# Spatial-gated layer, two local attention layers, rotary attention and slot mixture

A Trainium2 kernel in Tile, and a series of changes to it. Each change is traced through the code, then its result is given.

A first phase normalises x, projects it into Z and applies two Toeplitz products with a gate, leaving a result per batch in the DRAM tile s0d; a setup phase then prepares weights in the const pool. The main phase writes four generators per batch: two passes of layer (windowed attention and a gated feed-forward), second (global attention and the final output) and moe (slot routing). A heap keyed by a planned time picks which generator is traced next, so each yield fixes how the streams interleave in code order. All streams share the SBUF pool wkB and the PSUM pool psB, where a wkB tag, built from a name and the stream's sid, owns the number of slots in nbufs (two if not listed), and a psB tag, a plain name, the number in npsum. Tile's dependency tracking orders engines and DMAs, and a slot passes to the next tile of its tag when all accesses of the earlier one are done.

## The inputs

The reference program's inputs, by name, type and shape:

~~~text
L0_attn_x: float32 [16, 512, 128]
L0_attn_w_in: float32 [256, 128]
L0_attn_b_in: float32 [256]
L0_attn_w_a: float32 [128, 1, 32]
L0_attn_b_a: float32 [128]
L0_attn_w_b: float32 [128, 1, 32]
L0_attn_b_b: float32 [128]
L0_attn_w_out: float32 [128, 256]
L0_attn_b_out: float32 [128]
L0_ffn_wqkv: float32 [2, 128, 1536]
L0_ffn_q_scale: float32 [2, 64]
L0_ffn_k_scale: float32 [2, 64]
L0_ffn_wo: float32 [2, 512, 128]
L0_ffn_ln_g: float32 [2, 128]
L0_ffn_ln_b: float32 [2, 128]
L0_ffn_w1: float32 [2, 128, 682]
L0_ffn_b1: float32 [2, 682]
L0_ffn_w2: float32 [2, 341, 128]
L0_ffn_b2: float32 [2, 128]
L1_attn_Wq: float32 [128, 128]
L1_attn_bq: float32 [128]
L1_attn_Wk: float32 [128, 128]
L1_attn_bk: float32 [128]
L1_attn_Wv: float32 [128, 128]
L1_attn_bv: float32 [128]
L1_attn_Wo: float32 [128, 128]
L1_attn_bo: float32 [128]
L1_ffn_gamma_x: float32 [128]
L1_ffn_gamma_slot: float32 [128]
L1_ffn_slot_embeds: float32 [8, 64, 128]
L1_ffn_w1: float32 [128, 512]
L1_ffn_w2: float32 [512, 128]
~~~

## The kernel

This version passes the check below.

~~~python
from contextlib import ExitStack
import numpy as np
import concourse.bass as bass
import concourse.tile as tile
from concourse import mybir
from concourse.masks import make_identity
F32 = mybir.dt.float32
F32R = mybir.dt.float32r
BF = mybir.dt.bfloat16
AF = mybir.ActivationFunctionType
ALU = mybir.AluOpType
AX = mybir.AxisListType
PSUM = bass.MemoryType.PSUM
DRAM = bass.MemoryType.DRAM
T = 512
D = 128
NW = 6
WS = 96
HID = 341
CH = [(0, 128), (128, 128), (256, 85)]
BIG = 1.0e30
ISQ8 = 1.0 / float(np.sqrt(8.0))
SQ128 = float(np.sqrt(128.0))
DBG = False
LTOT = 96.0
ATOT = 133.0
MTOT = 33.0
PLAN = [("L0", 0.0, 0.98), ("L0b", 1.03, 0.98), ("L1", 2.06, 0.98), ("M", 2.16, 0.8)]
def tables():
    f = np.float32
    half = np.arange(0, 64, 2, dtype=f)
    inv = f(1.0) / f(10000.0) ** (half / f(64))
    t = np.arange(T, dtype=f)
    fr = t[:, None] * inv[None, :]
    base = (half + f(0.4 * 64)) / f(1.4 * 64)
    power = (t - f(T // 2)) / f(32.0)
    sc = base[None, :] ** power[:, None]
    cos, sin = np.cos(fr), np.sin(fr)
    rot = np.stack(
        [
            np.concatenate([cos * sc, cos * sc], 1),
            np.concatenate([-sin * sc, sin * sc], 1),
            np.concatenate([cos / sc, cos / sc], 1),
            np.concatenate([-sin / sc, sin / sc], 1),
        ]
    ).astype(f)
    theta = f(10000.0) ** (-np.arange(0, 8, 2, dtype=f) / f(8))
    fr = t[:, None] * theta[None, :]
    rm = np.concatenate([np.cos(fr), np.sin(fr)], 1).astype(f)
    c, s = rm[:, ::2], rm[:, 1::2]
    rope = np.stack(
        [
            np.concatenate([c, s], 1),
            np.concatenate([-s, c], 1),
            np.concatenate([-c, -s], 1),
            np.concatenate([s, -c], 1),
        ]
    ).astype(f)
    tau = np.arange(64)[:, None]
    kap = np.arange(128)[None, :]
    ok = (kap >= tau) & (kap <= tau + 64)
    m = np.where(ok, 0.0, -BIG).astype(f)
    m0 = np.where(ok & (kap >= 64), 0.0, -BIG).astype(f)
    mask = np.zeros((128, 4, 128), f)
    for p in range(4):
        mask[:64, p] = m0 if p == 0 else m
        mask[64:, p] = m
    return rot, rope, mask.reshape(128, 512)
def bc_row(ap, parts):
    return ap.rearrange("(o d) -> o d", o=1).to_broadcast([parts, ap.shape[0]])
def body(ctx, tc, a):
    nc = tc.nc
    NB = a["x"].shape[0]
    V, S, G, PE = nc.vector, nc.scalar, nc.gpsimd, nc.tensor
    dma = nc.sync.dma_start
    bcp = NW * NB
    const = ctx.enter_context(tc.tile_pool(name="const", bufs=1))
    dram = ctx.enter_context(tc.tile_pool(name="dram", bufs=1, space=DRAM))
    psA = ExitStack()
    pools = [psA.enter_context(tc.tile_pool(name="psA", bufs=4, space=PSUM))]
    def pst(par, nm):
        return pools[0].tile([128, 512], F32, tag=f"ps{par}", name=nm)
    s0d = dram.tile([NB, T, D], F32, name="s0d")
    ident = const.tile([128, 128], F32, name="ident")
    make_identity(nc, ident)
    identb = const.tile([128, 128], BF, name="identb")
    V.tensor_copy(identb, ident)
    mhalf = const.tile([128, 16], F32, name="mhalf")
    G.memset(mhalf, -0.5)
    def layer_stats(pool, src, par, nm):
        st = pool.tile([128, 4, 6], F32, tag=f"st{par}", name=f"st{nm}")
        mv = pool.tile([128, 4, 2], F32, tag=f"mv{par}", name=f"mv{nm}")
        for p in range(4):
            V.bn_stats(st[:, p, :], src[:, p, :])
            V.bn_aggr(mv[:, p, :], st[:, p, :])
        ve = pool.tile([128, 4], F32, tag=f"ve{par}", name=f"ve{nm}")
        V.tensor_scalar(ve, mv[:, :, 1], 1e-5, None, ALU.add)
        rs = pool.tile([128, 4], F32, tag=f"rs{par}", name=f"rs{nm}")
        G.tensor_tensor(rs, ve, mhalf[:, 0:4], ALU.pow)
        return mv, rs
    def normalise(dst, src, mv, rs):
        for p in range(4):
            V.tensor_scalar(dst[:, p, :], src[:, p, :], mv[:, p, 0:1], rs[:, p : p + 1], ALU.subtract, ALU.mult)
    def transpose4(dst, src, par, nm, eng):
        pt = pst(par, nm)
        for p in range(4):
            PE.transpose(pt[:, p * 128 : p * 128 + 128], src(p), ident)
        eng(dst, pt)
    with ExitStack() as st:
        big = st.enter_context(tc.tile_pool(name="big", bufs=1))
        wk = st.enter_context(tc.tile_pool(name="wk", bufs=2))
        winT = big.tile([128, 256], F32, name="winT")
        dma(out=winT, in_=a["w_inT"])
        binb = big.tile([128, 256], F32, name="binb")
        dma(out=binb, in_=bc_row(a["b_in"], 128))
        bab = big.tile([bcp, 2, 128], F32, name="bab")
        dma(out=bab[:, 0, :], in_=bc_row(a["b_a"], bcp))
        dma(out=bab[:, 1, :], in_=bc_row(a["b_b"], bcp))
        woutT = big.tile([128, 2, 128], F32, name="woutT")
        dma(out=woutT, in_=a["w_outT"].rearrange("(k c) h -> c k h", k=2))
        V.tensor_scalar(woutT, woutT, 0.5, None, ALU.mult)
        boutb = big.tile([bcp, 128], F32, name="boutb")
        dma(out=boutb, in_=bc_row(a["b_out"], bcp))
        Z = big.tile([128, 256, WS], F32, name="Z")
        xnTs = []
        for i in range(2):
            t = big.tile([128, 32 + T + 64], F32, name=f"xnTp{i}")
            V.memset(t, 0.0)
            xnTs.append(t)
        for b in range(NB):
            par = b % 2
            xt = wk.tile([128, 4, 128], F32, tag="xA", name=f"xA{b}")
            dma(out=xt, in_=a["x"][b].rearrange("(n p) d -> p n d", p=128))
            mv, rs = layer_stats(wk, xt, 0, f"A{b}")
            xn = wk.tile([128, 4, 128], F32, tag="xnA", name=f"xnA{b}")
            normalise(xn, xt, mv, rs)
            xnT = xnTs[par]
            transpose4(xnT[:, 32 : 32 + T], lambda p: xn[:, p, :], par, f"ptA{b}", S.copy)
            for w2 in range(NW // 2):
                pz = pst(par, f"pz{b}_{w2}")
                for i in range(2):
                    w = w2 * 2 + i
                    PE.matmul(pz[:, i * 256 : i * 256 + 256], xnT[:, WS * w : WS * w + 128], winT, start=True, stop=True)
                V.tensor_tensor(
                    Z[:, :, :bcp].rearrange("r c (w b) -> r w c b", b=NB)[:, 2 * w2 : 2 * w2 + 2, :, b],
                    pz.rearrange("r (w c) -> r w c", w=2),
                    binb[:, None, :].to_broadcast([128, 2, 256]),
                    ALU.add,
                )
        G.memset(Z[0:32, :, 0:NB], 0.0)
        for g in range(26):
            c0 = 5 * g
            n = min(5, 128 - c0)
            tp = wk.tile([128, 2, 5, WS], F32, tag="toep", name=f"toep{g}", bufs=3)
            res = []
            for k, nm in enumerate(("wpad_a", "wpad_b")):
                w = a[nm]
                src = bass.AP(w.tensor, w.offset + c0 * 224, [[1, 128], [224, n], [1, WS]])
                dma(out=tp[:, k, :n, :], in_=src)
                pc = pst(k, f"pc{g}_{k}")
                for j in range(n):
                    PE.matmul(pc[:bcp, j * WS : (j + 1) * WS], Z[:, 128 * k + c0 + j, :bcp], tp[:, k, j, :], start=True, stop=True)
                cv = wk.tile([bcp, 5, WS], F32, tag=f"cv{k}", name=f"cv{g}_{k}")
                V.tensor_tensor(
                    cv[:, :n, :],
                    pc[:bcp, : n * WS].rearrange("p (c t) -> p c t", t=WS),
                    bab[:, k, c0 : c0 + n, None].to_broadcast([bcp, n, WS]),
                    ALU.add,
                )
                th = wk.tile([bcp, 5, WS], F32, tag=f"th{k}", name=f"th{g}_{k}")
                S.activation(th[:, :n, :], cv[:, :n, :], AF.Tanh, scale=0.5)
                res.append((cv, th))
            for k in range(2):
                V.scalar_tensor_tensor(
                    Z[:bcp, 128 * k + c0 : 128 * k + c0 + n, :],
                    res[1 - k][1][:, :n, :], 1.0, res[k][0][:, :n, :], ALU.add, ALU.mult,
                )
        for q in range(WS // 4):
            yt = wk.tile([128, 4, 2, bcp], F32, tag="yt", name=f"yt{q}")
            for h2 in range(2):
                pt = pst(h2, f"py{q}_{h2}")
                ptv = pt[:, : 4 * bcp].rearrange("c (i k w) -> c i k w", i=2, k=2)
                for i in range(2):
                    for k in range(2):
                        PE.transpose(ptv[:, i, k, :], Z[:bcp, 128 * k : 128 * k + 128, 4 * q + 2 * h2 + i], ident[:bcp, :bcp])
                S.copy(yt[:, 2 * h2 : 2 * h2 + 2], ptv)
            po = pst(q % 2, f"po{q}")
            for i in range(4):
                for k in range(2):
                    PE.matmul(po[:bcp, i * 128 : i * 128 + 128], yt[:, 3 - i, k, :], woutT[:, k, :], start=(k == 0), stop=(k == 1))
            so = wk.tile([bcp, 4, 128], F32, tag="so", name=f"so{q}")
            V.tensor_tensor(so, po[:bcp].rearrange("p (i d) -> p i d", i=4), boutb[:, None, :].to_broadcast([bcp, 4, 128]), ALU.add)
            t0 = 92 - 4 * q
            for w in range(NW):
                if WS * w + t0 < T:
                    dma(out=s0d[:, WS * w + t0 : WS * w + t0 + 4, :], in_=so[w * NB : (w + 1) * NB])
    wo = const.tile([128, 2, 4, 128], F32, name="wo")
    w1h = const.tile([128, 2, 2 * HID], F32R, name="w1h")
    w1l = const.tile([128, 2, 2 * HID], F32R, name="w1l")
    w2 = const.tile([128, 2, 3, 128], F32, name="w2")
    b1 = const.tile([128, 2, 2, 3], F32, name="b1")
    rot = const.tile([128, 2, 2, 4, 2, 64], F32, name="rot")
    maskb = const.tile([128, 512], BF, name="maskb")
    rope = const.tile([128, 4, 4, 8], F32, name="rope")
    wl1 = const.tile([128, 384], F32, name="wl1")
    bl1 = const.tile([128, 384], F32, name="bl1")
    wol1 = const.tile([128, 128], F32, name="wol1")
    bol1 = const.tile([128, 128], F32, name="bol1")
    wf1 = const.tile([128, 512], F32, name="wf1")
    wf2 = const.tile([128, 4, 128], F32, name="wf2")
    seh = const.tile([128, 512], F32R, name="seh")
    sel = const.tile([128, 512], F32R, name="sel")
    wqd = dram.tile([2, 4, 128, 2, 384], F32R, name="wqd")
    ones2 = const.tile([128, 128], F32R, name="ones2")
    with ExitStack() as st:
        sp = st.enter_context(tc.tile_pool(name="setup", bufs=1))
        onesf = sp.tile([128, 128], F32, name="onesf")
        V.memset(onesf, 1.0)
        V.tensor_copy(ones2, onesf)
        for l in range(2):
            wq = sp.tile([128, 1536], F32, name="wq", tag="wq")
            dma(out=wq, in_=a["wqkv"][l])
            wqh = sp.tile([128, 1536], F32R, name="wqh", tag="wqh")
            V.tensor_copy(wqh, wq)
            wql = sp.tile([128, 1536], F32R, name="wql", tag="wql")
            V.tensor_tensor(wql, wq, wqh.bitcast(F32), ALU.subtract)
            for k, t in enumerate((wqh, wql)):
                dma(out=wqd[l].rearrange("c p k n -> k p c n")[k].bitcast(F32), in_=t.bitcast(F32).rearrange("p (c n) -> p c n", c=4))
            dma(out=wo[:, l], in_=a["wo"][l].rearrange("(c p) d -> p c d", p=128))
            w1 = sp.tile([128, 2 * HID], F32, name="w1", tag="w1")
            dma(out=w1, in_=a["w1"][l])
            for j, (r, n) in enumerate(CH):
                dma(out=w2[:n, l, j, :], in_=a["w2"][l, r : r + n, :])
                for k in range(2):
                    dma(out=b1[:n, l, k, j : j + 1], in_=a["b1"][l, k * HID + r : k * HID + r + n].rearrange("(p o) -> p o", o=1))
            dma(out=w2[85:86, l, 2, :], in_=a["b2"][l : l + 1, :])
            lgb = sp.tile([128, 2], F32, name=f"lgb{l}")
            dma(out=lgb[:, 0:1], in_=a["ln_g"][l].rearrange("(p o) -> p o", o=1))
            dma(out=lgb[:, 1:2], in_=a["ln_b"][l].rearrange("(p o) -> p o", o=1))
            for k in range(2):
                for j, (r, n) in enumerate(CH):
                    pb = pst(j % 2, f"pb{l}{k}{j}")
                    PE.matmul(pb[:n, 0:1], w1[:, k * HID + r : k * HID + r + n], lgb[:, 1:2], start=True, stop=True)
                    V.tensor_tensor(b1[:n, l, k, j : j + 1], b1[:n, l, k, j : j + 1], pb[:n, 0:1], ALU.add)
            V.tensor_scalar(w1, w1, lgb[:, 0:1], None, ALU.mult)
            V.tensor_copy(w1h[:, l, :], w1)
            V.tensor_tensor(w1l[:, l, :], w1, w1h[:, l, :].bitcast(F32), ALU.subtract)
            qkb = sp.tile([128, 2, 64], F32, name=f"qkb{l}")
            dma(out=qkb[:, 0, :], in_=bc_row(a["q_scale"][l], 128))
            dma(out=qkb[:, 1, :], in_=bc_row(a["k_scale"][l], 128))
            V.tensor_scalar(qkb[:, 0, :], qkb[:, 0, :], 8.0, None, ALU.mult)
            qks = sp.tile([128, 2, 64], F32, name=f"qks{l}")
            V.tensor_copy(qks[:, :, 0:32], qkb[:, :, 32:64])
            V.tensor_copy(qks[:, :, 32:64], qkb[:, :, 0:32])
            for i in range(4):
                rt = sp.tile([128, 4, 64], F32, name=f"rt{l}{i}", tag="rt", bufs=2)
                dma(out=rt, in_=a["rot"][i].rearrange("(n p) d -> p n d", p=128))
                sc = (qks if i % 2 else qkb)[:, i // 2, :]
                V.tensor_tensor(rot[:, l, i % 2, :, i // 2, :], rt, sc[:, None, :].to_broadcast([128, 4, 64]), ALU.mult)
        mf = sp.tile([128, 512], F32, name="mf")
        dma(out=mf, in_=a["mask"])
        V.tensor_copy(maskb, mf)
        for i in range(4):
            dma(out=rope[:, i], in_=a["rope"][i].rearrange("(n p) d -> p n d", p=128))
        for i, nm in enumerate("qkv"):
            dma(out=wl1[:, i * 128 : i * 128 + 128], in_=a[f"W{nm}T"])
            dma(out=bl1[:, i * 128 : i * 128 + 128], in_=bc_row(a[f"b{nm}"], 128))
        dma(out=wol1, in_=a["WoT"])
        dma(out=bol1, in_=bc_row(a["bo"], 128))
        dma(out=wf1, in_=a["wf1"])
        dma(out=wf2, in_=a["wf2"].rearrange("(j p) d -> p j d", p=128))
        gx = sp.tile([128, 2], F32, name="gx")
        dma(out=gx[:, 0:1], in_=a["gamma_x"].rearrange("(p o) -> p o", o=1))
        dma(out=gx[:, 1:2], in_=a["gamma_slot"].rearrange("(p o) -> p o", o=1))
        V.tensor_scalar(wf1, wf1, gx[:, 0:1], None, ALU.mult)
        gg = sp.tile([128, 1], F32, name="gg")
        V.tensor_tensor(gg, gx[:, 0:1], gx[:, 1:2], ALU.mult)
        se = sp.tile([128, 4, 128], F32, name="se")
        dma(out=se, in_=a["slots"].rearrange("(n p) d -> p n d", p=128))
        sq = sp.tile([128, 4, 128], F32, name="sesq")
        ss = sp.tile([128, 4], F32, name="sess")
        for p in range(4):
            S.activation(sq[:, p, :], se[:, p, :], AF.Square, accum_out=ss[:, p : p + 1])
        V.tensor_scalar(ss, ss, 1e-24, None, ALU.max)
        sr = sp.tile([128, 4], F32, name="sesr")
        G.tensor_tensor(sr, ss, mhalf[:, 0:4], ALU.pow)
        V.tensor_scalar(sr, sr, SQ128, None, ALU.mult)
        for p in range(4):
            V.tensor_scalar(se[:, p, :], se[:, p, :], sr[:, p : p + 1], None, ALU.mult)
        seT = sp.tile([128, 512], F32, name="seT")
        transpose4(seT, lambda p: se[:, p, :], 0, "pse", lambda d, s: V.tensor_scalar(d, s, gg, None, ALU.mult))
        V.tensor_copy(seh, seT)
        V.tensor_tensor(sel, seT, seh.bitcast(F32), ALU.subtract)
    psA.close()
    pools[0] = ctx.enter_context(tc.tile_pool(name="psB", bufs=1, space=PSUM))
    wk = ctx.enter_context(tc.tile_pool(name="wkB", bufs=2))
    pers = ctx.enter_context(tc.tile_pool(name="pers", bufs=1))
    Vt = pers.tile([128, 4, 17, 16], F32, name="Vt")
    G.memset(Vt, 1.0)
    scr = dram.tile([2, 2, 16, 4, 8, 512], F32R, name="scr")
    nbufs = {
        "s0": 5, "q0": 4, "B0": 2, "h0": 2, "hT0": 2, "wq0": 2, "rt0": 2, "kT0": 4, "qT0": 4, "vs0": 4, "v0": 4, "y0": 5, "xi0": 3,
        "sa": 5, "QSa": 1, "KSa": 1, "qka": 2, "xTa": 1, "s1a": 1, "x1a": 1, "ona": 1,
        "sb": 2, "Db": 1, "Cb": 1, "xrb": 1, "xTb": 1, "slb": 1,
    }
    npsum = {"pq": 1, "sc": 2, "tr": 2, "s": 2, "pv": 1}
    ow = wk.tile([128, 512], F32, tag="sa", name="ow", bufs=nbufs["sa"])
    V.memset(ow, 1.0)
    for i in range(2):
        for k in range(2):
            dma(out=scr[i, k, :, 3].bitcast(F32), in_=ow)
    cnt = [0]
    def mk(sid, b, dflt):
        def tl(shape, tag, dt=F32):
            cnt[0] += 1
            tg = f"{tag}{sid}"
            return wk.tile(shape, dt, tag=tg, name=f"{tag}{sid}_{b}_{cnt[0]}", bufs=nbufs.get(tg, 2))
        def pt_(nm, tag=dflt):
            cnt[0] += 1
            return pools[0].tile([128, 512], F32, tag=tag, name=f"{nm}{sid}_{b}_{cnt[0]}", bufs=npsum[tag])
        def quad(src, nm, tag=dflt):
            pt = pt_(nm, tag)
            for p in range(4):
                PE.transpose(pt[:, p * 128 : p * 128 + 128], src(p), ident)
            return pt
        def split(pt, tag):
            t = tl([128, 2, 512], tag, F32R)
            S.copy(t[:, 0, :], pt)
            V.tensor_tensor(t[:, 1, :], pt, t[:, 0, :].bitcast(F32), ALU.subtract)
            return t
        return tl, pt_, quad, split
    def mm3(out, lh, ll, rh, rl, start=True, stop=True):
        PE.matmul(out, lh, rh, start=start, stop=False)
        PE.matmul(out, lh, rl, start=False, stop=False)
        PE.matmul(out, ll, rh, start=False, stop=stop)
    def load_x(tl, b, tag):
        x = tl([128, 4, 128], tag)
        dma(out=x, in_=a["x"][b].rearrange("(n p) d -> p n d", p=128))
        return x
    def layer(b, l, box):
        tl, pt_, quad, split = mk("0", b, "tr")
        if l == 0:
            xf = load_x(tl, b, "xi")
            mv, rs = layer_stats(wk, xf, "_0", f"B{b}")
            normalise(xf, xf, mv, rs)
            box[b] = xf
        xf = box[b]
        def shift(src):
            h = tl([128, 4, 128], "h")
            dma(out=h[:, :, 0:64], in_=src[:, :, 0:64])
            dma(out=h[1:128, :, 64:128], in_=src[0:127, :, 64:128])
            dma(out=h[0:1, 1:4, 64:128], in_=src[127:128, 0:3, 64:128])
            G.memset(h[0:1, 0, 64:128], 0.0)
            return h
        h = shift(xf)
        yield 4
        hT = split(quad(lambda p: h[:, p, :], "hT"), "hT")
        oT = tl([128, 4, 512], "B")
        yield 2
        def proj(c):
            wq = tl([128, 2, 384], "wq", F32R)
            G.dma_start(out=wq, in_=wqd[l, c])
            ss = tl([128, 4, 4], "ss")
            rt = tl([128, 4, 4, 64], "rt")
            v = tl([128, 4, 2, 65], "v")
            G.memset(v[:, :, :, 64:65], 1.0)
            for p in range(4):
                pq = pt_("pq", "pq")
                cs = slice(p * 128, p * 128 + 128)
                mm3(pq[:, 0:384], hT[:, 0, cs], hT[:, 1, cs], wq[:, 0, :], wq[:, 1, :])
                q3 = pq[:, 0:256].rearrange("t (g d) -> t g d", g=4)
                sq = tl([128, 4, 64], "q")
                S.activation(sq, q3, AF.Square)
                S.copy(v[:, p, :, 0:64], pq[:, 256:384].rearrange("t (h d) -> t h d", h=2))
                t1 = tl([128, 2, 2, 64], "q")
                V.tensor_tensor(
                    t1, pq[:, 0:256].rearrange("t (i h d) -> t i h d", i=2, h=2),
                    rot[:, l, 0, p, :, None, :].to_broadcast([128, 2, 2, 64]), ALU.mult,
                )
                t2 = tl([128, 2, 2, 2, 32], "q")
                V.tensor_tensor(
                    t2, pq[:, 0:256].rearrange("t (i h s d) -> t i h s d", i=2, h=2, s=2)[:, :, :, ::-1, :],
                    rot[:, l, 1, p].rearrange("t i (s d) -> t i s d", s=2)[:, :, None, :, :].to_broadcast([128, 2, 2, 2, 32]), ALU.mult,
                )
                V.tensor_reduce(ss[:, p, :], sq, AX.X, ALU.add)
                G.tensor_tensor(
                    rt[:, p].rearrange("t g d -> t (g d)"), t1.rearrange("t i h d -> t (i h d)"),
                    t2.rearrange("t i h s d -> t (i h s d)"), ALU.add,
                )
                yield 1.3
            vs = tl([128, 4, 2, 65], "vs")
            G.memset(vs[0:64, 0], 0.0)
            dma(out=vs[0:64, 1:4], in_=v[64:128, 0:3])
            dma(out=vs[64:128], in_=v[0:64])
            ssf = ss.rearrange("t p g -> t (p g)")
            V.tensor_scalar(ssf, ssf, 1e-24, None, ALU.max)
            y = tl([128, 4, 4], "y")
            G.tensor_tensor(y.rearrange("t p g -> t (p g)"), ssf, mhalf, ALU.pow)
            G.tensor_tensor(rt[:, :, 2:4, :], rt[:, :, 2:4, :], y[:, :, 2:4, None].to_broadcast([128, 4, 2, 64]), ALU.mult)
            yield 1
            qT = tl([128, 512], "qT")
            S.copy(qT, quad(lambda p: rt[:, p, 0:2, :].rearrange("t g d -> t (g d)"), "qT"))
            yield 1
            kT = tl([128, 512], "kT")
            S.copy(kT, quad(lambda p: rt[:, p, 2:4, :].rearrange("t g d -> t (g d)"), "kT"))
            yield 1
            pj[c] = (qT, kT, v, vs, y)
        def attend(c):
            qT, kT, v, vs, y = pj.pop(c)
            o = tl([128, 4, 2, 64], "s")
            for hh in range(2):
                r0 = 64 * hh
                sc = pt_("sc", "sc")
                s4 = sc.rearrange("t (p k) -> t p k", p=4)
                PE.matmul(sc, identb, maskb, start=True, stop=False)
                for u in range(8):
                    q0 = 64 * (u % 2)
                    k0 = 64 if u == 0 else 0
                    PE.matmul(
                        s4[q0 : q0 + 64, u // 2, k0:128],
                        qT[r0 : r0 + 64, 64 * u : 64 * u + 64],
                        kT[r0 : r0 + 64, 64 * (u - 1) + k0 : 64 * (u + 1)],
                        start=False, stop=(u >= 6),
                    )
                yield 1.2
                m = tl([128, 4], "m")
                V.tensor_reduce(m, s4, AX.X, ALU.max)
                nb_ = tl([128, 4], "nb")
                V.scalar_tensor_tensor(nb_, m, -1.0, y[:, :, hh], ALU.mult, ALU.mult)
                pr = tl([128, 4, 128], "s")
                for p in range(4):
                    S.activation(pr[:, p, :], s4[:, p, :], AF.Exp, bias=nb_[:, p : p + 1], scale=y[:, p, hh : hh + 1])
                yield 1.5
                prT = tl([128, 512], "s")
                S.copy(prT, quad(lambda p: pr[:, p, :], "prT"))
                yield 0.8
                po = pt_("po")
                po3 = po[:, 0:260].rearrange("t (p d) -> t p d", p=4)
                for u in range(8):
                    q0 = 64 * (u % 2)
                    PE.matmul(
                        po3[q0 : q0 + 64, u // 2, :],
                        prT[:, 64 * u : 64 * u + 64],
                        (v if u % 2 else vs)[:, u // 2, hh, :],
                        start=True, stop=True,
                    )
                ri = tl([128, 4], "ri")
                V.reciprocal(ri, po3[:, :, 64])
                V.tensor_tensor(o[:, :, hh, :], po3[:, :, 0:64], ri[:, :, None].to_broadcast([128, 4, 64]), ALU.mult)
                yield 0.8
            S.copy(oT[:, c, :], quad(lambda p: o[:, p].rearrange("t h d -> t (h d)"), "oT"))
            yield 0.8
        pj = {}
        yield from proj(0)
        for c in range(4):
            if c < 3:
                yield from proj(c + 1)
            yield from attend(c)
        pw = pt_("pw")
        for p in range(4):
            for c in range(4):
                PE.matmul(pw[:, p * 128 : p * 128 + 128], oT[:, c, p * 128 : p * 128 + 128], wo[:, l, c, :], start=(c == 0), stop=(c == 3))
        V.tensor_tensor(xf, xf, pw.rearrange("t (p d) -> t p d", p=4), ALU.add)
        yield 4
        h = shift(xf)
        yield 3
        mv, rs = layer_stats(wk, h, "_0", f"C{b}{l}")
        normalise(h, h, mv, rs)
        yield 3
        hnT = split(quad(lambda p: h[:, p, :], "hnT"), "hT")
        hh = tl([128, 3, 512], "B")
        G.memset(hh[64:128, 2, :], 1.0)
        yield 2
        for j, (r, n) in enumerate(CH):
            pg = pt_("pg")
            cs = slice(HID + r, HID + r + n)
            mm3(pg[:n], w1h[:, l, cs], w1l[:, l, cs], hnT[:, 0, :], hnT[:, 1, :])
            gl = tl([128, 512], "s")
            S.activation(gl[:n], pg[:n], AF.Gelu, bias=b1[:n, l, 1, j : j + 1])
            pa = pt_("pa")
            cs = slice(r, r + n)
            mm3(pa[:n], w1h[:, l, cs], w1l[:, l, cs], hnT[:, 0, :], hnT[:, 1, :])
            V.scalar_tensor_tensor(hh[:n, j, :], pa[:n], b1[:n, l, 0, j : j + 1], gl[:n], ALU.add, ALU.mult)
            yield 1.5
        pw = pt_("pw2")
        for p in range(4):
            for j, (r, n) in enumerate(CH):
                n1 = 86 if j == 2 else n
                PE.matmul(pw[:, p * 128 : p * 128 + 128], hh[:n1, j, p * 128 : p * 128 + 128], w2[:n1, l, j, :], start=(j == 0), stop=(j == 2))
        V.tensor_tensor(xf, xf, pw.rearrange("t (p d) -> t p d", p=4), ALU.add)
        yield 3
    def second(b, box, xrs, prs):
        g0 = box.pop(b)
        tl, pt_, quad, split = mk("a", b, "s")
        x = load_x(tl, b, "s")
        s0 = tl([128, 4, 128], "s")
        dma(out=s0, in_=s0d[b].rearrange("(n p) d -> p n d", p=128))
        th = tl([128, 4, 128], "s")
        S.activation(th, g0, AF.Tanh, scale=0.5)
        V.scalar_tensor_tensor(th, th, 1.0, g0, ALU.add, ALU.mult)
        G.tensor_tensor(th, th, s0, ALU.mult)
        x1 = tl([128, 4, 128], "x1")
        V.scalar_tensor_tensor(x1, th, 0.5, x, ALU.mult, ALU.add)
        yield 3
        mv, rs = layer_stats(wk, x1, "_a", f"D{b}")
        xn1 = tl([128, 4, 128], "s")
        normalise(xn1, x1, mv, rs)
        nn = tl([128, 4], "nn")
        V.tensor_tensor(nn, mv[:, :, 1], rs, ALU.mult)
        V.tensor_tensor(nn, nn, rs, ALU.mult)
        V.tensor_scalar(nn, nn, 128.0, 1e-24, ALU.mult, ALU.max)
        rr = tl([128, 4], "rr")
        G.tensor_tensor(rr, nn, mhalf[:, 0:4], ALU.pow)
        V.tensor_scalar(rr, rr, SQ128, None, ALU.mult)
        xr = mk("b", b, "s")[0]([128, 4, 129], "xr")
        G.memset(xr[:, :, 128:129], 1.0)
        for p in range(4):
            V.tensor_scalar(xr[:, p, 0:128], xn1[:, p, :], rr[:, p : p + 1], None, ALU.mult)
        xrs[b] = xr
        yield 3
        xnT = tl([128, 512], "xT")
        S.copy(xnT, quad(lambda p: xn1[:, p, :], "xnT"))
        yield 1
        qk = [tl([128, 4, 128], "qk") for _ in range(2)]
        for p in range(4):
            py = pt_("py")
            PE.matmul(py[:, :384], xnT[:, p * 128 : p * 128 + 128], wl1, start=True, stop=True)
            yb = tl([128, 48, 4, 2], "s")
            V.tensor_tensor(yb.rearrange("t h i e -> t (h i e)"), py[:, :384], bl1, ALU.add)
            t1 = tl([128, 48, 2, 4], "s")
            t2 = tl([128, 48, 2, 4], "s")
            for k_, t in ((0, t1), (1, t2)):
                G.tensor_tensor(
                    t, yb[:, :, None, :, k_].to_broadcast([128, 48, 2, 4]),
                    rope[:, k_, p].rearrange("t (a i) -> t a i", a=2)[:, None, :, :].to_broadcast([128, 48, 2, 4]), ALU.mult,
                )
            t1f = t1.rearrange("t h a i -> t (h a i)")
            t2f = t2.rearrange("t h a i -> t (h a i)")
            for i in range(2):
                G.tensor_tensor(qk[i][:, p, :], t1f[:, 128 * i : 128 * i + 128], t2f[:, 128 * i : 128 * i + 128], ALU.add)
            G.tensor_tensor(
                Vt[:, p, 0:16, 0:8], t1f[:, 256:384].rearrange("t (h i) -> t h i", i=8),
                t2f[:, 256:384].rearrange("t (h i) -> t h i", i=8), ALU.add,
            )
            yield 2
        sc_ = scr[b % 2]
        QS = tl([128, 4, 512], "QS", F32R)
        KS = tl([128, 4, 512], "KS", F32R)
        for i in range(2):
            pq = quad(lambda p: qk[i][:, p, :], "pqk")
            hi = tl([128, 512], "s", F32R)
            S.copy(hi, pq)
            lo = tl([128, 512], "s", F32R)
            V.tensor_tensor(lo, pq, hi.bitcast(F32), ALU.subtract)
            for j, t in enumerate((hi, lo, hi) if i else (hi, hi, lo)):
                dma(out=sc_[i, :, j].bitcast(F32), in_=t.bitcast(F32))
            G.dma_start(out=(KS if i else QS), in_=sc_[i].rearrange("(G g) j r t -> (g j r) G t", G=4))
            yield 3
        yield 4
        mx = tl([128, 4, 4, 4], "mx")
        for G_ in range(4):
            for qt in range(4):
                for g in range(4):
                    sc = pt_("s1")
                    PE.matmul(sc, QS[32 * g : 32 * g + 24, G_, qt * 128 : qt * 128 + 128], KS[32 * g : 32 * g + 24, G_, :], start=True, stop=True)
                    V.tensor_reduce(mx[:, qt, G_, g : g + 1], sc, AX.X, ALU.max)
                    yield 0.7
        pm = pt_("pm")
        for qt in range(4):
            PE.transpose(pm[:16, qt * 128 : qt * 128 + 128], mx[:, qt].rearrange("t a b -> t (a b)"), ident)
        mh = tl([16, 512], "s", F32R)
        S.activation(mh, pm[:16], AF.Copy, scale=-1.0)
        ml = tl([16, 512], "s", F32R)
        V.scalar_tensor_tensor(ml, pm[:16], -1.0, mh.bitcast(F32), ALU.mult, ALU.subtract)
        dma(out=sc_[0, :, 3, 0, :].bitcast(F32), in_=mh.bitcast(F32))
        dma(out=sc_[0, :, 3, 1, :].bitcast(F32), in_=ml.bitcast(F32))
        G.dma_start(out=QS, in_=sc_[0].rearrange("(G g) j r t -> (g j r) G t", G=4))
        yield 10
        on = tl([128, 4, 4, 4, 8], "on")
        for G_ in range(4):
            pv = pt_("pv", "pv")
            for kt in range(4):
                es = []
                for g in range(4):
                    sc = pt_("s2")
                    PE.matmul(sc, KS[32 * g : 32 * g + 26, G_, kt * 128 : kt * 128 + 128], QS[32 * g : 32 * g + 26, G_, :], start=True, stop=True)
                    e = tl([128, 512], "s")
                    S.activation(e, sc, AF.Exp, scale=ISQ8)
                    es.append(e)
                    yield 0.6
                for g in range(4):
                    PE.matmul(
                        pv[32 * g : 32 * g + 32, :], Vt[:, kt, 4 * G_ + g : 4 * G_ + g + 2, :].rearrange("t h r -> t (h r)"), es[g],
                        start=(kt == 0), stop=(kt == 3),
                    )
            ou = tl([128, 512], "s")
            S.copy(ou, pv)
            yield 0.5
            pu4 = quad(lambda p: ou[:, p * 128 : p * 128 + 128], "pu").rearrange("t (p g r) -> t p g r", p=4, g=4)
            ri = tl([128, 4, 4], "ri1")
            V.reciprocal(ri, pu4[:, :, :, 8])
            V.tensor_tensor(on[:, :, G_], pu4[:, :, :, 0:8], ri[:, :, :, None].to_broadcast([128, 4, 4, 8]), ALU.mult)
            yield 0.8
        o5 = on.rearrange("t p a g (i e) -> t p (a g) i e", e=2)
        t1 = tl([128, 4, 16, 2, 4], "s")
        t2 = tl([128, 4, 16, 2, 4], "s")
        for k_, t in ((0, t1), (1, t2)):
            for hf in range(2):
                G.tensor_tensor(
                    t[:, :, :, hf, :], o5[:, :, :, :, k_],
                    rope[:, 2 + k_, :, None, 4 * hf : 4 * hf + 4].to_broadcast([128, 4, 16, 4]), ALU.mult,
                )
        ao = tl([128, 4, 128], "s")
        G.tensor_tensor(ao.rearrange("t p c -> t (p c)"), t1.rearrange("t p h a i -> t (p h a i)"), t2.rearrange("t p h a i -> t (p h a i)"), ALU.add)
        yield 3
        aoT = tl([128, 512], "xT")
        S.copy(aoT, quad(lambda p: ao[:, p, :], "aoT"))
        pw = pt_("pwo")
        for p in range(4):
            PE.matmul(pw[:, p * 128 : p * 128 + 128], aoT[:, p * 128 : p * 128 + 128], wol1, start=True, stop=True)
        s1 = tl([128, 4, 128], "s1")
        V.tensor_tensor(s1, pw.rearrange("t (p d) -> t p d", p=4), bol1[:, None, :].to_broadcast([128, 4, 128]), ALU.add)
        yield 2
        Cx, prx = prs.pop(b)
        tl, pt_, quad, split = mk("b", b, "s")
        xo = tl([128, 4, 128], "sl")
        for s2 in range(2):
            pu = pt_("puo")
            for i in range(2):
                p = 2 * s2 + i
                for st_ in range(4):
                    PE.matmul(pu[:, i * 129 : i * 129 + 129], Cx[:, st_, p * 128 : p * 128 + 128], prx[:, st_, :], start=(st_ == 0), stop=(st_ == 3))
            u3 = pu[:, 0:258].rearrange("s (i d) -> s i d", i=2)
            rc = tl([128, 2], "rc")
            V.reciprocal(rc, u3[:, :, 128])
            V.tensor_scalar(rc, rc, 0.5, None, ALU.mult)
            th = tl([128, 2, 128], "s")
            for i in range(2):
                S.activation(th[:, i, :], u3[:, i, 0:128], AF.Tanh, scale=rc[:, i : i + 1])
            V.scalar_tensor_tensor(th, th, 1.0, u3[:, :, 0:128], ALU.add, ALU.mult)
            G.tensor_tensor(th, th, s1[:, 2 * s2 : 2 * s2 + 2, :], ALU.mult)
            for i in range(2):
                V.scalar_tensor_tensor(xo[:, 2 * s2 + i, :], th[:, i, :], rc[:, i : i + 1], x1[:, 2 * s2 + i, :], ALU.mult, ALU.add)
            yield 2
        dma(out=a["out"][b].rearrange("(n p) d -> p n d", p=128), in_=xo)
        yield 0
    def moe(b, xrs, prs):
        xr = xrs.pop(b)
        tl, pt_, quad, split = mk("b", b, "s")
        xrT = split(quad(lambda p: xr[:, p, 0:128], "xrT"), "xT")
        yield 1
        mc = tl([128, 4], "mc")
        for st_ in range(4):
            pl = pt_("plT")
            cs = slice(st_ * 128, st_ * 128 + 128)
            mm3(pl, seh[:, cs], sel[:, cs], xrT[:, 0, :], xrT[:, 1, :])
            V.tensor_reduce(mc[:, st_ : st_ + 1], pl, AX.X, ALU.max)
            yield 1
        def neg_rows(m, nm):
            pm = pt_(nm)
            for k_ in range(4):
                PE.matmul(pm[0:1, k_ * 128 : k_ * 128 + 128], m[:, k_ : k_ + 1], ident, start=True, stop=True)
            rh = tl([1, 512], "s", F32R)
            S.activation(rh, pm[0:1], AF.Copy, scale=-1.0)
            rl = tl([1, 512], "s", F32R)
            V.scalar_tensor_tensor(rl, pm[0:1], -1.0, rh.bitcast(F32), ALU.mult, ALU.subtract)
            return rh, rl
        rh, rl = neg_rows(mc, "pmc")
        yield 2
        mr = tl([128, 4], "mr")
        Dx = tl([128, 4, 512], "D")
        for p in range(4):
            pl = pt_("pl")
            cs = slice(p * 128, p * 128 + 128)
            mm3(pl, xrT[:, 0, cs], xrT[:, 1, cs], seh, sel)
            V.tensor_reduce(mr[:, p : p + 1], pl, AX.X, ALU.max)
            PE.matmul(pl, ones2[0:1, :], rh, start=False, stop=False, skip_group_check=True)
            PE.matmul(pl, ones2[0:1, :], rl, start=False, stop=True, skip_group_check=True)
            S.activation(Dx[:, p, :], pl, AF.Exp)
            yield 1.5
        rh, rl = neg_rows(mr, "pmr")
        yield 2
        Cx = tl([128, 4, 512], "C")
        for st_ in range(4):
            pl = pt_("plT2")
            cs = slice(st_ * 128, st_ * 128 + 128)
            mm3(pl, seh[:, cs], sel[:, cs], xrT[:, 0, :], xrT[:, 1, :], stop=False)
            PE.matmul(pl, ones2[0:1, :], rh, start=False, stop=False)
            PE.matmul(pl, ones2[0:1, :], rl, start=False, stop=True)
            S.activation(Cx[:, st_, :], pl, AF.Exp)
            yield 1.2
        sl = tl([128, 4, 128], "sl")
        for s2 in range(2):
            psl = pt_("psl")
            for i in range(2):
                st_ = 2 * s2 + i
                for p in range(4):
                    PE.matmul(psl[:, i * 129 : i * 129 + 129], Dx[:, p, st_ * 128 : st_ * 128 + 128], xr[:, p, :], start=(p == 0), stop=(p == 3))
            rc = tl([128, 2], "rc")
            V.reciprocal(rc, psl[:, 0:258].rearrange("s (i d) -> s i d", i=2)[:, :, 128])
            for i in range(2):
                S.activation(sl[:, 2 * s2 + i, :], psl[:, i * 129 : i * 129 + 128], AF.Copy, scale=rc[:, i : i + 1])
            yield 2
        slT = tl([128, 512], "s")
        S.copy(slT, quad(lambda p: sl[:, p, :], "slT"))
        yield 1
        hf_ = tl([128, 4, 512], "D")
        for j in range(4):
            ph = pt_("ph")
            PE.matmul(ph, wf1[:, j * 128 : j * 128 + 128], slT, start=True, stop=True)
            S.activation(hf_[:, j, :], ph, AF.Gelu)
            yield 1
        prx = tl([128, 4, 129], "xr")
        G.memset(prx[:, :, 128:129], 1.0)
        pp = pt_("pp")
        for st_ in range(4):
            for j in range(4):
                PE.matmul(pp[:, st_ * 128 : st_ * 128 + 128], hf_[:, j, st_ * 128 : st_ * 128 + 128], wf2[:, j, :], start=(j == 0), stop=(j == 3))
        S.copy(prx[:, :, 0:128], pp.rearrange("s (a d) -> s a d", a=4))
        prs[b] = (Cx, prx)
        yield 4
    import heapq
    box, xrs, prs = {}, {}, {}
    heap = []
    TOT = {"L0": LTOT, "L1": ATOT, "M": MTOT}
    for b in range(NB):
        for k, (nm, st, ln) in enumerate(PLAN):
            heap.append([b + st, k, b, nm, ln, 0.0, None])
    heapq.heapify(heap)
    while heap:
        t, k, b, nm, ln, acc, gen = heapq.heappop(heap)
        if gen is None:
            gen = {"L0": lambda: layer(b, 0, box), "L0b": lambda: layer(b, 1, box), "L1": lambda: second(b, box, xrs, prs), "M": lambda: moe(b, xrs, prs)}[nm]()
        try:
            w = next(gen)
        except StopIteration:
            if DBG and b == 0:
                print(nm, acc)
            continue
        tot = TOT[nm[:2]]
        assert acc + w <= tot * 1.0001, (nm, acc + w)
        heapq.heappush(heap, [t + w / tot * ln, k, b, nm, ln, acc + w, gen])
def arrays_of(inputs):
    g = lambda n: np.ascontiguousarray(np.asarray(inputs[n]))
    tr = lambda n: np.ascontiguousarray(np.asarray(inputs[n]).T)
    rot, rope, mask = tables()
    def wpad(n):
        w = np.asarray(inputs[n])
        return np.pad(w.reshape(w.shape[0], w.shape[2]), ((0, 0), (96, 96)))
    return {
        "x": g("L0_attn_x"),
        "w_inT": tr("L0_attn_w_in"),
        "b_in": g("L0_attn_b_in"),
        "wpad_a": wpad("L0_attn_w_a"),
        "b_a": g("L0_attn_b_a"),
        "wpad_b": wpad("L0_attn_w_b"),
        "b_b": g("L0_attn_b_b"),
        "w_outT": tr("L0_attn_w_out"),
        "b_out": g("L0_attn_b_out"),
        "wqkv": np.ascontiguousarray(g("L0_ffn_wqkv").reshape(2, 128, 3, 4, 128).transpose(0, 1, 3, 2, 4)).reshape(2, 128, 1536),
        "q_scale": g("L0_ffn_q_scale"),
        "k_scale": g("L0_ffn_k_scale"),
        "wo": g("L0_ffn_wo"),
        "ln_g": g("L0_ffn_ln_g"),
        "ln_b": g("L0_ffn_ln_b"),
        "w1": g("L0_ffn_w1"),
        "b1": g("L0_ffn_b1"),
        "w2": g("L0_ffn_w2"),
        "b2": g("L0_ffn_b2"),
        "WqT": tr("L1_attn_Wq"),
        "bq": g("L1_attn_bq"),
        "WkT": tr("L1_attn_Wk"),
        "bk": g("L1_attn_bk"),
        "WvT": tr("L1_attn_Wv"),
        "bv": g("L1_attn_bv"),
        "WoT": tr("L1_attn_Wo"),
        "bo": g("L1_attn_bo"),
        "gamma_x": g("L1_ffn_gamma_x"),
        "gamma_slot": g("L1_ffn_gamma_slot"),
        "slots": g("L1_ffn_slot_embeds").reshape(512, 128),
        "wf1": g("L1_ffn_w1"),
        "wf2": g("L1_ffn_w2"),
        "rot": rot,
        "rope": rope,
        "mask": mask,
    }
def program(arrays):
    import concourse.bacc as bacc
    nc = bacc.Bacc("TRN2", target_bir_lowering=False, num_devices=1)
    a = {}
    named = {}
    for k, v in arrays.items():
        named[f"in_{k}_dram"] = v
        a[k] = nc.dram_tensor(f"in_{k}_dram", v.shape, mybir.dt.from_np(v.dtype), kind="ExternalInput").ap()
    a["out"] = nc.dram_tensor("out_0_dram", arrays["x"].shape, F32, kind="ExternalOutput").ap()
    with tile.TileContext(nc) as tc, ExitStack() as ctx:
        body(ctx, tc, a)
    return nc, named
def kernel(**inputs):
    from concourse.bass_utils import run_bass_kernel_spmd
    nc, named = program(arrays_of(inputs))
    r = run_bass_kernel_spmd(nc, [named], core_ids=[0])
    return r.results[0]["out_0_dram"]
~~~

## The check

Each version is built for the chip and then run in the instruction-level simulator with its race detector on. The run must end, and the outputs must be finite and agree with the reference within bounds. A version can fail by a data race (a PSUM bank conflict among them), a semaphore race, a deadlock, NaN or inf, wrong values, a read of memory that it has not written, or a refusal by the build. The simulator fills memory that was never written with NaN and refuses most reads of bytes that still belong to an earlier tile. Tile gives a tile its slot at its first write; tiles of one tag take their slots in the order in which the code first writes them, while other ready work may be reordered; a deadlock over slots is found when the kernel is built.

## Change 1, to the kernel above

~~~diff
--- before.py
+++ after.py
@@ -21,10 +21,10 @@
 BIG = 1.0e30
 ISQ8 = 1.0 / float(np.sqrt(8.0))
 SQ128 = float(np.sqrt(128.0))
-DBG = False
-LTOT = 96.0
-ATOT = 133.0
-MTOT = 33.0
+DBG = True
+LTOT = 98.0
+ATOT = 152.0
+MTOT = 36.0
 PLAN = [("L0", 0.0, 0.98), ("L0b", 1.03, 0.98), ("L1", 2.06, 0.98), ("M", 2.16, 0.8)]
 def tables():
     f = np.float32
~~~

The change turns DBG on and raises LTOT, ATOT and MTOT, so that each yield advances its stream by a smaller step and the order in which the streams are traced shifts. Two things are to be checked: whether moe(b) still sets prs[b] before second(b) pops it, and whether tiles of shared tags such as s0 and kT0 still get slots without a circular wait under the new interleaving.

`moe` stores `prs[b] = (Cx, prx)` after 28.8 units of yield from b + 2.16. With MTOT 36 and span 0.8 that piece is traced at b + 2.80. `second` reaches `prs.pop(b)` after 128.4 units from b + 2.06, which with ATOT 152 and span 0.98 is b + 2.888. The heap takes the smaller time first, so the entry exists. The stream totals 95.9, 132.4 and 32.8 stay below the asserted limits, and DBG only prints.

At LTOT 98 one unit moves a layer stream by 0.01. `L0b` of batch b does its last work at b + 1.959 and `L0` of batch b + 2 starts at b + 2, so at most two layer streams overlap. Each holds chunks c and c + 1 in kT0: four tiles, four slots. In s0 each holds o and either pr or prT, since the quad reads pr before prT is written: four tiles, five slots. Tag sc holds one tile per stream in two slots. In the single xrb slot `second` last reads prx after 130.4 units, at b + 2.901, and the next batch's xr is written at b + 3.079. Each of these first writes finds a slot whose users all stand earlier in the code, so no wait closes a circle.

Verdict: it passes the check.

Result: the version passed the check.

## Change 2, to the kernel above

~~~diff
--- before.py
+++ after.py
@@ -299,8 +299,8 @@
     G.memset(Vt, 1.0)
     scr = dram.tile([2, 2, 16, 4, 8, 512], F32R, name="scr")
     nbufs = {
-        "s0": 5, "q0": 4, "B0": 2, "h0": 2, "hT0": 2, "wq0": 2, "rt0": 2, "kT0": 4, "qT0": 4, "vs0": 4, "v0": 4, "y0": 5, "xi0": 3,
-        "sa": 5, "QSa": 1, "KSa": 1, "qka": 2, "xTa": 1, "s1a": 1, "x1a": 1, "ona": 1,
+        "s0": 6, "q0": 6, "B0": 2, "h0": 2, "hT0": 2, "wq0": 2, "rt0": 2, "kT0": 3, "qT0": 3, "vs0": 3, "v0": 3, "xi0": 3,
+        "sa": 6, "QSa": 1, "KSa": 1, "qka": 2, "xTa": 1, "s1a": 1, "x1a": 1, "ona": 1,
         "sb": 2, "Db": 1, "Cb": 1, "xrb": 1, "xTb": 1, "slb": 1,
     }
     npsum = {"pq": 1, "sc": 2, "tr": 2, "s": 2, "pv": 1}
~~~

The change gives s0, q0 and sa six slots each, cuts kT0, qT0, vs0 and v0 to three, and drops the y0 entry, leaving it the default of two. Two things are to be checked: whether the slots of kT0, qT0, vs0, v0 and y0 cover the tiles that interleaved layer streams hold between proj and attend, and whether the pools fit in SBUF.

`proj(c + 1)` is traced before `attend(c)`, so a layer stream holds two chunks. `L0` of batch 1 starts at 1.0 and `L0b` of batch 0 at 1.03, so v0 is first written in the order L0 chunk 0, L0b chunk 0, L0 chunk 1, L0b chunk 1. Three slots serve the first three; the fourth waits at `G.memset(v[:, :, :, 64:65], 1.0)`.

L0b's chunk-1 product for p = 0 holds the single pq slot, because its `S.copy(v[:, p, :, 0:64], ...)` needs that v. L0's chunk-1 product for p = 3 is next in pq and waits. Without it ss, y and the kT quad of L0's chunk 1 cannot form. In tag tr that quad precedes the prT quads of both streams' `attend(0)`, so no chunk-0 v is freed: the circle closes.

The two y0 slots are also one short for L0's chunk 1, but its `ALU.pow` is not ready until p = 3 is done. SBUF is no obstacle: const 40.5, wkB 160.3 and pers 4.25 KiB total about 205.

Verdict: it deadlocks.

Result: the version deadlocked.

~~~text
DeadlockException: Deadlock detected!
Tile xrb_0_1191_6766 (needed by I-6767, InstMemset from kernel.py::714) is waiting for a slot of tag 'xrb' of pool 'wkB' (bufs=1); all of that tag's slots are held by xrb_0_616_4741.
Tile xi0_3_1273_7065 (needed by I-7066, InstDMACopy from kernel.py::338) is waiting for a slot of tag 'xi0' of pool 'wkB' (bufs=3); all of that tag's slots are held by xi0_0_1_2293, xi0_1_197_3077, xi0_2_588_4625.
Tile v0_0_277_3334 (needed by I-3335, InstMemset from kernel.py::366) is waiting for a slot of tag 'v0' of pool 'wkB' (bufs=3); all of that tag's slots are held by v0_0_225_3174, v0_1_206_3120, v0_1_257_3275.
[cut]
~~~

## Change 3, to the kernel above

~~~diff
--- before.py
+++ after.py
@@ -299,8 +299,8 @@
     G.memset(Vt, 1.0)
     scr = dram.tile([2, 2, 16, 4, 8, 512], F32R, name="scr")
     nbufs = {
-        "s0": 5, "q0": 4, "B0": 2, "h0": 2, "hT0": 2, "wq0": 2, "rt0": 2, "kT0": 4, "qT0": 4, "vs0": 4, "v0": 4, "y0": 5, "xi0": 3,
-        "sa": 5, "QSa": 1, "KSa": 1, "qka": 2, "xTa": 1, "s1a": 1, "x1a": 1, "ona": 1,
+        "s0": 6, "q0": 4, "B0": 2, "h0": 2, "hT0": 2, "wq0": 2, "rt0": 2, "kT0": 4, "qT0": 4, "vs0": 4, "v0": 4, "y0": 5, "xi0": 3,
+        "sa": 6, "QSa": 1, "KSa": 1, "qka": 2, "xTa": 1, "s1a": 1, "x1a": 1, "ona": 1,
         "sb": 2, "Db": 1, "Cb": 1, "xrb": 1, "xTb": 1, "slb": 1,
     }
     npsum = {"pq": 1, "sc": 2, "tr": 2, "s": 2, "pv": 1}
~~~

The change raises the slot counts of tags s0 and sa in wkB from five to six each and leaves all other counts alone. Two things are to be checked: whether wkB with the two added 2 KiB slots per partition still fits in SBUF beside const and pers, and whether long-held s0 tiles such as o are freed without a circular wait between the layer streams.

wkB is opened after const and before `pers = ctx.enter_context(tc.tile_pool(name="pers", bufs=1))`. The const tiles take about 40.5 KiB per partition: rot 8, w1h and w1l 5.3 each, wo 4, w2 3, four tables of 2 and smaller ones. In wkB the layer tags take 97.25 KiB, with s0 now 12 and B0 16; the second tags 41.1, with sa now 12; the moe tags 28.2. That is 166.6 KiB. The Trainium skill's page "SBUF — State Buffer" gives about 208 KiB usable. const and wkB together take 207.1, so wkB still enters and less than 1 KiB remains. pers holds Vt, `[128, 4, 17, 16]` in F32, which is 4352 bytes or 4.25 KiB. It has no room.

For s0, each layer stream holds o from the end of hh = 0 until the oT quad, plus one of pr or prT. Two overlapping streams make four tiles for six slots, so no circular wait arises there. The allocation of pers is what breaks.

Verdict: the build refuses it.

Result: the version was refused by the build.

~~~text
ValueError: Not enough space for pool "pers" with 4.25 kb per partition, max_allocated=0 in MemoryType.SB. There was 0.6875 kb per partition left
  Pool allocated at kernel.py:297
  line 801, in kernel: nc, named = program(arrays_of(inputs))
  line 796, in program: with tile.TileContext(nc) as tc, ExitStack() as ctx:
~~~

## Change 4, to the kernel above

~~~diff
--- before.py
+++ after.py
@@ -299,8 +299,8 @@
     G.memset(Vt, 1.0)
     scr = dram.tile([2, 2, 16, 4, 8, 512], F32R, name="scr")
     nbufs = {
-        "s0": 5, "q0": 4, "B0": 2, "h0": 2, "hT0": 2, "wq0": 2, "rt0": 2, "kT0": 4, "qT0": 4, "vs0": 4, "v0": 4, "y0": 5, "xi0": 3,
-        "sa": 5, "QSa": 1, "KSa": 1, "qka": 2, "xTa": 1, "s1a": 1, "x1a": 1, "ona": 1,
+        "s0": 6, "q0": 6, "B0": 2, "h0": 2, "hT0": 2, "wq0": 2, "rt0": 2, "kT0": 4, "qT0": 4, "vs0": 4, "v0": 4, "y0": 5, "xi0": 3,
+        "sa": 6, "QSa": 1, "KSa": 1, "qka": 2, "xTa": 1, "s1a": 1, "x1a": 1, "ona": 1,
         "sb": 2, "Db": 1, "Cb": 1, "xrb": 1, "xTb": 1, "slb": 1,
     }
     npsum = {"pq": 1, "sc": 2, "tr": 2, "s": 2, "pv": 1}
~~~

The change raises s0 and sa from five slots to six and q0 from four to six, with every other count as before. Two things are to be checked: whether each reused q0 slot is rewritten only after the readers of its earlier sq, t1 or t2 have finished, and whether the enlarged wkB fits in each SBUF partition together with const and pers.

Each p step of `proj` writes three q0 tiles: sq, t1 and t2. `V.tensor_reduce(ss[:, p, :], sq, AX.X, ALU.add)` reads sq, and the `G.tensor_tensor` into `rt[:, p]` reads t1 and t2, all before `yield 1.3`. Tile frees a slot only after all accesses of its tile, so with six slots a rewrite waits for these readers on VectorE and GpSimd. The reuse is ordered.

A q0 tile is 1 KiB and an s0 or sa tile 2 KiB, so the diff adds 2 KiB to each tag. The layer tags now take 99.25 KiB: s0 12, q0 6, B0 16, hT0, rt0, qT0 and kT0 32, xi0 and wq0 12, h0 4, v0 and vs0 16.25, small tiles 1. The second tags take 41.1 and the moe tags 28.2, making 168.6 KiB. const already holds 40.5. The sum of 209.1 exceeds the roughly 208 KiB usable by the Trainium skill's page "SBUF — State Buffer". pers would lack its 4.25 KiB too, but wkB is opened first and does not fit.

Verdict: the build refuses it.

Result: the version was refused by the build.

~~~text
ValueError: Not enough space for pool "wkB" with 168.59375 kb per partition, max_allocated=0 in MemoryType.SB. There was 167.28125 kb per partition left
  Pool allocated at kernel.py:296
  line 801, in kernel: nc, named = program(arrays_of(inputs))
  line 796, in program: with tile.TileContext(nc) as tc, ExitStack() as ctx:
~~~

## Change 5, on top of change 1

~~~diff
--- before.py
+++ after.py
@@ -25,7 +25,7 @@
 LTOT = 98.0
 ATOT = 152.0
 MTOT = 36.0
-PLAN = [("L0", 0.0, 0.98), ("L0b", 1.03, 0.98), ("L1", 2.06, 0.98), ("M", 2.16, 0.8)]
+PLAN = [("L0", 0.0, 1.0), ("L0b", 1.03, 1.0), ("L1", 2.06, 1.0), ("M", 2.16, 0.85)]
 def tables():
     f = np.float32
     half = np.arange(0, 64, 2, dtype=f)
~~~

The change lengthens the PLAN spans of L0, L0b and L1 from 0.98 to 1.0 and of M from 0.8 to 0.85, keeping all start times. Two things are to be checked: whether the single xrb and Cb slots are released by second(b) before the next batch's first writes need them, and whether the two layer streams' interleaving lets every s0 and v0 tile get a slot.

Within a batch, the psl matmuls in `moe` are the last readers of xr, and the memset of prx into the same xrb slot follows them. `second` last reads prx and Cx in the `pu` matmuls with s2 = 1, after 130.4 of 152 units from b + 2.06: b + 2.918. The next batch's xr is first written at b + 3.06 + 3/152, or b + 3.080, and its Cx at b + 3.16 + 0.85 × 15/36, or b + 3.514. Both single slots have only earlier users. `prs[b]` is set at b + 2.84, before the pop at b + 2.905.

A layer unit is now 1/98. `L0b` of batch b does its last add into xf after 92.9 units, at b + 1.978, and only an empty resume follows at b + 2.009. `L0` of batch b + 2 starts at b + 2, so two streams at most hold layer tiles. Each holds v for chunks c and c + 1: four tiles, four slots. Each holds o and one of pr or prT in s0: four tiles, five slots. Each of these first writes finds a slot whose users stand earlier in the code.

Verdict: it passes the check.

Result: the version passed the check.
